# A change to a kernel

A Trainium2 kernel in raw Bass. Each change is traced through the code before it is run; then its result is given, and at the end why.

## The inputs

The reference program's inputs, by name, type and shape:

~~~text
x: float32 [50000, 128]
src: int32 [12500]
dst: int32 [12500]
edge_attr_128: float32 [12500, 128]
L0_gnn_u: float32 [1, 16]
L0_gnn_W1: float32 [272, 128]
L0_gnn_b1: float32 [128]
L0_gnn_g1: float32 [128]
L0_gnn_be1: float32 [128]
L0_gnn_W2: float32 [128, 128]
L0_gnn_b2: float32 [128]
L0_gnn_g2: float32 [128]
L0_gnn_be2: float32 [128]
L0_gnn_W3: float32 [128, 128]
L0_gnn_b3: float32 [128]
L1_gnn_W_l0: float32 [128, 128]
L1_gnn_b_l0: float32 [128]
L1_gnn_W_r0: float32 [128, 128]
L1_gnn_W_l1: float32 [128, 128]
L1_gnn_b_l1: float32 [128]
L1_gnn_W_r1: float32 [128, 128]
~~~

## The kernel

This version passes the check below. Parts that the changes do not touch are left out, as marked.

~~~python
from contextlib import ExitStack
import concourse.bass as bass
from concourse import mybir
F32 = mybir.dt.float32
BF16 = mybir.dt.bfloat16
I32 = mybir.dt.int32
ALU = mybir.AluOpType
ACT = mybir.ActivationFunctionType
P = 128
J = 4
G = P * J
F = 128
U = 6
LN_EPS = 1e-5
NORM_EPS = 1e-12
class Schedule:
    def __init__(self, kinds):
        self.kinds = kinds
    def kind(self, n):
        return self.kinds[n] if 0 <= n < len(self.kinds) else None
    def upto(self, n, *which):
        which = which or ("node", "tail", "edge")
        return sum(k in which for k in self.kinds[:max(n + 1, 0)])
class Place:
    APART = (mybir.EngineType.Pool, mybir.EngineType.SP)
    passed = None
    def __init__(self, i, turns=1, reg=None):
        self.i, self.turns, self.reg = i, turns, reg
    def value(self, f):
        a = f(self.i)
        if self.reg is None:
            return a
        step = f(self.i + U) - a
        assert all(f(self.i + U * t) == a + step * t for t in range(self.turns))
        return a + self.reg * step if step else a
    def wait(self, eng, sem, f, apart=False):
        if f(self.i) > 0:
            eng.wait_ge(sem, self.value(f))
            if self.reg is not None and (apart or eng.engine in self.APART):
                eng.sem_inc(self.passed, 1)
        else:
            assert f(self.i + U * (self.turns - 1)) <= 0
    def idle(self, eng):
        if self.reg is not None:
            eng.sem_inc(self.passed, 1)
        return eng.drain()
def run_phase(eng, sched, depth, body):
    length = len(sched.kinds) + depth
    blocks = -(-length // U)
    def pattern(b):
        return [sched.kind(n) for n in range(b * U - depth, b * U + U)]
    b = 0
    while b < blocks:
        e = b + 1
        if b * U - depth >= U:
            while e < blocks and pattern(e) == pattern(b) and (e + 1) * U <= len(sched.kinds):
                e += 1
        if e - b >= 2:
            with eng.Fori(0, e - b) as turn:
                for u in range(U):
                    body(Place(b * U + u, e - b, turn))
        else:
            e = b + 1
            for i in range(b * U, min(e * U, length)):
                body(Place(i))
        b = e
def build(nc, A, out, debug=None):
    N = A["x"].shape[0]
    E = A["src"].shape[0]
    NG = N // G
    TAIL = (N - NG * G) // J
    assert (N - NG * G) % J == 0 and E % J == 0
    EG = -(-E // G)
    SLOTS = EG * G
    ETAIL = (E - (EG - 1) * G) // J
    H = -(-N // P)
    ROWS = N + SLOTS
    D_U = A["L0_gnn_u"].shape[1]
# ... lines 79 to 84 left out
    DEPTH1, DEPTH2 = 8, 5
    with ExitStack() as ctx:
        def sb(name, shape, dt=F32):
            return ctx.enter_context(nc.sbuf_tensor(name, shape, dt))
        def ps(name, shape):
            return ctx.enter_context(nc.psum_tensor(name, shape, F32))
        def sem(name):
            return ctx.enter_context(nc.semaphore(name))
        x1_table = nc.dram_tensor("x1_table", [ROWS, F], F32, kind="Internal").ap()
        h1_table = nc.dram_tensor("h1_table", [ROWS, F], F32, kind="Internal").ap()
        def node_rows(table, k):
            return table[0:NG * G].rearrange("(g p j) f -> g p (j f)", p=P, j=J)[k]
        def tail_rows(table):
            return table[NG * G:N].rearrange("(p j) f -> p (j f)", j=J)
        def edge_rows(table, k):
            return table[N:ROWS].rearrange("(g p j) f -> g p (j f)", p=P, j=J)[k]
        wbuf = sb("wbuf", [P, 8, F])
        w1x, w1e, w2c, w3c, wr0, wl0, wr1, wl1 = [wbuf[:, i, :] for i in range(8)]
        xg = sb("xg", [P, 6, J, F])
# ... lines 104 to 115 left out
        identity = sb("identity", [P, P])
# ... lines 117 to 123 left out
        row_idx = sb("row_idx", [P, EG, J], I32)
        out_idx = sb("out_idx", [P, EG, J], I32)
        same = sb("same", [P, SLOTS], BF16)
        inv_count = sb("inv_count", [P, SLOTS])
# ... lines 128 to 130 left out
        idx_now = sb("idx_now", [P, 2, J], I32)
# ... lines 132 to 146 left out
        ea = sb("ea", [P, 2, J, F])
        aggT = sb("aggT", [P, 2, G])
        r2 = sb("r2", [P, 2, G])
        v3 = sb("v3", [P, 2, J, F])
        x1 = sb("x1", [P, 3, J, F])
        x1T = sb("x1T", [P, 2, G])
        rows = sb("rows", [P, 3, J, F])
# ... lines 154 to 166 left out
        bn6 = sb("bn6", [P, 2, J, 6])
        bn2 = sb("bn2", [P, 2, J, 2])
# ... lines 169 to 172 left out
        bank = [ps(f"bank{i}", [P, G]) for i in range(8)]
        Place.passed = sem("passed")
# ... lines 175 to 185 left out
        with nc.Block() as block:
            @block.sync
            def _(sp):
                sp.dma_start(raw[:, 0, :], A["L0_gnn_W2"]).then_inc(w_in[0], 16)
                sp.dma_start(raw[:, 1, :], A["L0_gnn_W3"]).then_inc(w_in[0], 16)
                for i, name in enumerate(["L1_gnn_W_r0", "L1_gnn_W_l0", "L1_gnn_W_r1", "L1_gnn_W_l1"]):
                    sp.dma_start(raw[:, 2 + i, :], A[name]).then_inc(w_in[0], 16)
                sp.dma_start(w1x, A["L0_gnn_W1"][0:F, :]).then_inc(w_in[0], 16)
                sp.dma_start(w1e, A["L0_gnn_W1"][F:2 * F, :]).then_inc(w_in[0], 16)
                sp.dma_start(w1u[:, :], A["L0_gnn_W1"][2 * F:2 * F + D_U, :]).then_inc(w_in[0], 16)
                sp.dma_start(u_col[:, :], A["L0_gnn_u"].rearrange("a d -> d a")).then_inc(w_in[0], 16)
                for i, name in enumerate(["b1", "g1", "be1", "g2", "be2"]):
                    sp.dma_start(cols[:, i:i + 1], A["L0_gnn_" + name].rearrange("(d a) -> d a", a=1)).then_inc(w_in[0], 16)
                for i, name in enumerate(["b2", "b3"]):
                    row = A["L0_gnn_" + name].rearrange("(a d) -> a d", a=1)
                    sp.dma_start(brow[:, i, :], row.to_broadcast([P, F])).then_inc(w_in[0], 16)
                for i, name in enumerate(["b_l0", "b_l1"]):
                    row = A["L1_gnn_" + name].rearrange("(a d) -> a d", a=1)
                    sp.dma_start(bl_wide[0:96, i, :], row.to_broadcast([96, F])).then_inc(w_in[0], 16)
                sp.wait_ge(consts, 1)
                whole = (EG - 1) * G
                for sbuf, name in ((src_c, "src"), (dst_c, "dst")):
                    sp.dma_start(sbuf[:, 0:EG - 1, :], A[name][0:whole].rearrange("(g p j) -> p g j", p=P, j=J)).then_inc(dst_in, 16)
                    sp.dma_start(sbuf[0:ETAIL, EG - 1, :], A[name][whole:E].rearrange("(p j) -> p j", j=J)).then_inc(dst_in, 16)
                sp.dma_start(next_c[:, 0:EG - 1, :], A["dst"][1:whole + 1].rearrange("(g p j) -> p g j", p=P, j=J)).then_inc(dst_in, 16)
                sp.dma_start(next_c[0:ETAIL - 1, EG - 1, :], A["dst"][whole + 1:E - J + 1].rearrange("(p j) -> p j", j=J)).then_inc(dst_in, 16)
                sp.dma_start(next_c[ETAIL - 1:ETAIL, EG - 1, 0:J - 1], A["dst"][E - J + 1:E].rearrange("(p j) -> p j", p=1)).then_inc(dst_in, 16)
            W_LOADS = 16 * (6 + 4 + 5 + 2 + 2)
            @block.gpsimd
            def _(pool):
                nc.gpsimd.memset(src_c[:, :, :], 0)
                nc.gpsimd.memset(dst_c[:, :, :], -1)
                nc.gpsimd.memset(dst_row[:, 0, 0:1], -2)
                nc.gpsimd.memset(next_c[:, :, :], -1).then_inc(prep_p, 1)
                pool.wait_ge(prep_p, 1)
                nc.gpsimd.iota(int_c[:, :, :], pattern=[[G, EG], [1, J]], base=1, channel_multiplier=J).then_inc(consts, 1)
                nc.gpsimd.memset(identity[:, :], 0.0).then_inc(prep_p, 1)
                nc.gpsimd.memset(centre[:, :], -1.0 / F).then_inc(prep_p, 1)
                pool.wait_ge(prep_p, 3)
                nc.gpsimd.affine_select(out=identity[:, :], in_=identity[:, :], compare_op=ALU.not_equal, fill=1.0,
                                        base=0, pattern=[[-1, P]], channel_multiplier=1).then_inc(consts, 1)
                nc.gpsimd.affine_select(out=centre[:, :], in_=centre[:, :], compare_op=ALU.not_equal, fill=1.0 - 1.0 / F,
                                        base=0, pattern=[[-1, P]], channel_multiplier=1).then_inc(consts, 1)
                nc.gpsimd.iota(iota_hi[:, :], pattern=[[1, H]], base=0, channel_multiplier=0,
                               allow_small_or_imprecise_dtypes=True).then_inc(consts, 1)
                nc.gpsimd.iota(iota_lo[:, :], pattern=[[1, P]], base=0, channel_multiplier=0,
                               allow_small_or_imprecise_dtypes=True).then_inc(consts, 1)
                nc.gpsimd.iota(iota_p[:, :], pattern=[[0, 1]], base=0, channel_multiplier=1,
                               allow_small_or_imprecise_dtypes=True).then_inc(consts, 1)
                nc.gpsimd.memset(ones3[:, :], 1.0).then_inc(consts, 1)
                nc.gpsimd.memset(avg[:, :], 1.0 / F).then_inc(consts, 1)
                nc.gpsimd.memset(bl_rows[:, :, :], 0.0).then_inc(consts, 1)
            CONSTS = 9
            @block.tensor
            def _(pe):
                pe.wait_ge(consts, CONSTS)
                pe.wait_ge(w_in[0], W_LOADS)
                for i in range(4):
                    pe.transpose(bank[0][:, i * F:(i + 1) * F], raw[:, 2 + i, :], identity[:, :])
                pe.matmul(bank[1][:, 0:1], w1u[:, :], u_col[:, :], start=True, stop=True)
                pe.wait_ge(prep_v, 2)
                pe.matmul(bank[2][:, 0:F], centre[:, :], scaled[:, 0, :], start=True, stop=True)
                pe.matmul(bank[2][:, F:2 * F], centre[:, :], scaled[:, 1, :], start=True, stop=True)
                pe.matmul(bank[3][:, 0:F], be_wide[:, 0, :], raw[:, 0, :], start=True, stop=True)
                pe.matmul(bank[3][:, F:2 * F], be_wide[:, 1, :], raw[:, 1, :], start=True, stop=True).then_inc(prep_p, 1)
            @block.vector
            def _(dve):
                links = [0]
                def link(ins):
                    links[0] += 1
                    ins.then_inc(chain, 1)
                    dve.wait_ge(chain, links[0])
                V = nc.vector
# ... lines 259 to 302 left out
        S = phase1
# ... lines 304 to 318 left out
        NODES = ("node", "tail")
        TABLE = 64
        L1 = len(S.kinds)
        def loaded1(n):
            return 16 * sum(S.kind(m) in NODES for m in range(n % 6, n + 1, 6))
        def rounds1(i):
            return i - 1
        def stat_rounds1(i):
            return min(i, L1 + 3) - 1
        def stored1(n, ring, kinds=("node", "tail", "edge")):
            return 16 * sum(S.kind(m) in kinds for m in range(n % ring, n + 1, ring)) if n >= 0 else 0
        def row_of(list_, first, size):
            return list_.rearrange("(a e) -> a e", a=1)[:, bass.ds(first, size)].to_broadcast([P, size])
        with nc.Block() as block:
# ... lines 333 to 486 left out
            def _(act):
                def body(at):
                    if at.i >= 2:
                        at.wait(act, var_done, rounds1)
                        nc.scalar.activation(std[:, at.i % 2, :], var[:, at.i % 2, :], ACT.Sqrt).then_inc(std_done, 1)
                    n = at.i - 1
                    if S.kind(n) is not None:
                        at.wait(act, pe_b, lambda i: i)
                        at.wait(act, pe_c, lambda i: i - 2)
                        nc.scalar.activation(r1[:, n % 2, :], bank[1][:, :], ACT.Relu, bias=c1).then_inc(r1_done, 1)
                    n = at.i - 3
                    if S.kind(n) is not None:
                        at.wait(act, pe_d, lambda i: i - 2)
                        at.wait(act, pe_e, lambda i: i - 4)
                        nc.scalar.activation(r2[:, n % 2, :], bank[3][:, :], ACT.Relu).then_inc(r2_done, 1)
                    n = at.i
                    if S.kind(n) is not None:
                        at.wait(act, pe_a, lambda i: i + 1)
                        at.wait(act, pe_b, lambda i: i - 1)
                        nc.scalar.copy(xT[:, n % 2, :], bank[0][:, :]).then_inc(xT_done, 1)
                    n = at.i - 6
                    if S.kind(n) in NODES:
                        at.wait(act, pe_f, lambda i: S.upto(i - 6, *NODES))
                        at.wait(act, pe_g, lambda i: S.upto(i - 8, *NODES))
                        nc.scalar.copy(x1T[:, n % 2, :], bank[5][:, :]).then_inc(x1T_done, 1)
                    n = at.i - 7
                    if S.kind(n) in NODES:
                        at.wait(act, pe_g, lambda i: S.upto(i - 7, *NODES))
                        at.wait(act, ssq_done, lambda i: J * S.upto(i - 8, *NODES))
                        at.wait(act, var_done, lambda i: rounds1(i - 1))
                        for j in range(J):
                            nc.scalar.activation(junk[:, j, :], bank[6][:, j * F:(j + 1) * F], ACT.Square,
                                                 accum_out=ssq[:, n % 2, j:j + 1]).then_inc(ssq_done, 1)
                run_phase(act, S, DEPTH1, body)
            @block.vector
            def _(dve):
                V = nc.vector
                def body(at):
# ... lines 525 to 594 left out
                    if S.kind(n) is not None:
                        at.wait(dve, pe_f, lambda i: S.upto(i - 8, *NODES))
                        at.wait(dve, x1_out[n % 3], lambda i: stored1(i - 8, 3))
                        for j in range(J):
                            ins = V.tensor_scalar(x1[:, n % 3, j, :], v3[:, n % 2, j, :], bn2[:, n % 2, j, 0:1],
                                                  inv[:, par, 8 + j:9 + j], ALU.subtract, ALU.mult)
                        ins.then_inc(x1_done, 1)
                    n = at.i - 4
                    if S.kind(n) is not None:
                        at.wait(dve, v3_done, lambda i: i - 3)
                        for j in range(J):
                            ins = V.bn_stats(bn6[:, n % 2, j, :], v3[:, n % 2, j, :])
                        ins.then_inc(bn6_done, 1)
                        at.wait(dve, bn6_done, lambda i: i - 3, apart=True)
                        for j in range(J):
                            ins = V.bn_aggr(bn2[:, n % 2, j, :], bn6[:, n % 2, j, :])
                        ins.then_inc(bn2_done, 1)
                    if S.kind(at.i) == "edge":
                        g = at.value(lambda i: S.upto(i, "edge") - 1)
                        first = at.value(lambda i: (S.upto(i, "edge") - 1) * G)
                        at.wait(dve, inv_count_done, lambda i: S.upto(i, "edge") - 2)
                        V.tensor_tensor_scan(count[:, e, :], same[:, bass.ds(first, G)], ones[:, :],
                                             0.0 if at.i < 3 else count[:, 1 - e, G - 1:G], ALU.mult, ALU.add).then_inc(count_done, 1)
                        at.wait(dve, src_row_in[e], lambda i: 16 * ((S.upto(i, "edge") + 1) // 2))
                        at.wait(dve, hot_src_done, lambda i: S.upto(i, "edge") - 1)
                        V.tensor_scalar(src_low[:, :], src_row[:, e, :], P - 1, None, ALU.bitwise_and).then_inc(low_done, 1)
                        at.wait(dve, count_done, lambda i: S.upto(i, "edge"))
                        V.reciprocal(inv_count[:, bass.ds(first, G)], count[:, e, :]).then_inc(inv_count_done, 1)
                        at.wait(dve, low_done, lambda i: S.upto(i, "edge"))
                        V.tensor_scalar(hot_src[:, bass.ds(first, G)], src_low[:, :], iota_p[:, 0:1], None, ALU.is_equal).then_inc(hot_src_done, 1)
                        at.wait(dve, table_part, lambda i: S.upto(i, "edge") - 1)
                        for j in range(J):
# ... lines 627 to 629 left out
                            ins = V.tensor_scalar(hot_lo[:, j, 1, :], iota_lo[:, :], dst_lo[:, g, j:j + 1], e_low[:, g, j:j + 1],
                                                  ALU.is_equal, ALU.mult)
                        ins.then_inc(hot_ready, 1)
                run_phase(dve, S, DEPTH1, body)
            @block.gpsimd
            def _(pool):
                Q = nc.gpsimd
                def body(at):
                    n = at.i - 1
                    if S.kind(n) is not None:
                        at.wait(pool, r1_done, lambda i: i)
                        at.wait(pool, pe_c, lambda i: i - 2)
                        Q.tensor_tensor(sq1[:, n % 2, :], r1[:, n % 2, :], r1[:, n % 2, :], ALU.mult).then_inc(sq1_done, 1)
                    n = at.i - 3
                    if S.kind(n) is not None:
                        at.wait(pool, r2_done, lambda i: i - 2)
                        at.wait(pool, pe_e, lambda i: i - 4)
                        Q.tensor_tensor(sq2[:, n % 2, :], r2[:, n % 2, :], r2[:, n % 2, :], ALU.mult).then_inc(sq2_done, 1)
                    n = at.i - 1
                    if S.kind(n) is not None:
                        at.wait(pool, pe_a, lambda i: i)
                        Q.tensor_tensor(xg[:, n % 6], xg[:, n % 6], bias3[:, :, :], ALU.add).then_inc(xb_done, 1)
                    n = at.i + 1
                    if S.kind(n) == "edge":
                        at.wait(pool, v3_done, lambda i: i - 4)
                        k = at.value(lambda i: S.upto(i + 1, "edge") - 1)
                        e = (n % 6) // 3
                        Q.tensor_copy(idx_now[:, e, :], x_idx[:, k, :]).then_inc(x_idx_now, 1)
                        at.wait(pool, x_idx_now, lambda i: S.upto(i + 1, "edge"))
                        for j in range(J):
                            Q.indirect_dma_start(out=xg[:, n % 6, j, :], out_offset=None, in_=A["x"],
                                                 in_offset=bass.IndirectOffsetOnAxis(ap=idx_now[:, e, j:j + 1], axis=0),
                                                 bounds_check=N - 1, oob_is_err=False).then_inc(xd_in[e], 16)
                run_phase(pool, S, DEPTH1, body)
        link_s = sem("link_s")
        RING = 4
        with nc.Block() as block:
            @block.tensor
            def _(pe):
                pe.wait_ge(table_copied, 1)
                for t in range(SLOTS // P):
                    g, j = divmod(t, J)
                    if t >= RING:
                        pe.wait_ge(selected, t - RING + 1)
                    q = hot_src[:, g * G:(g + 1) * G].rearrange("p (i j) -> p j i", j=J)[:, j, :]
                    for part in range(2):
                        mm = pe.matmul(bank[t % RING][:, 0:H], q, slot_table[:, part, :], start=(part == 0), stop=(part == 1))
                    mm.then_inc(looked_up, 1)
            @block.vector
            def _(dve):
                V = nc.vector
                links = [0]
                def link(ins):
                    links[0] += 1
                    ins.then_inc(link_s, 1)
                    dve.wait_ge(link_s, links[0])
                link(V.tensor_copy(slot_int[:, 0, :], slot_sum[:, :]))
                link(V.tensor_scalar(slot_int[:, 1, :], slot_int[:, 0, :], P - 1, None, ALU.bitwise_and))
                link(V.tensor_scalar(slot_int[:, 0, :], slot_int[:, 0, :], -P, None, ALU.bitwise_and))
                V.tensor_copy(slot_table[:, :, :], slot_int[:, :, :]).then_inc(table_copied, 1)
                for t in range(SLOTS // P):
                    g, j = divmod(t, J)
                    dve.wait_ge(looked_up, t + 1)
                    if t >= 2:
                        dve.wait_ge(selected, t - 1)
                    V.scalar_tensor_tensor(out=entries[:, t % 2, :], in0=iota_hi[:, :], scalar=src_hi[:, g, j:j + 1],
                                           in1=bank[t % RING][:, 0:H], op0=ALU.is_equal, op1=ALU.mult,
                                           accum_out=found[:, g, j:j + 1]).then_inc(selected, 1)
                dve.wait_ge(selected, SLOTS // P)
                link(V.tensor_scalar(fsel[:, 0], found[:, :, :], 0.0, None, ALU.is_gt))
                link(V.tensor_tensor(fsel[:, 1], found[:, :, :], src_f, ALU.subtract))
                link(V.tensor_scalar(fsel[:, 1], fsel[:, 1], float(N - 1), None, ALU.add))
                link(V.tensor_tensor(fsel[:, 1], fsel[:, 1], fsel[:, 0], ALU.mult))
                link(V.tensor_tensor(fsel[:, 1], fsel[:, 1], src_f, ALU.add))
                link(V.tensor_copy(row_idx[:, :, :], fsel[:, 1]))
        scattered = sem("scattered")
        def sage_phase(S, name, first_node, wr_e, wl_e, bias_e, res_e):
            LS = len(S.kinds)
# ... lines 708 to 717 left out
            ALL = ("node", "tail", "edge")
            FULL = ALL if res_e else NODES
            def up(n, *k):
                return S.upto(n, *k)
            def in_slot(n, ring, kinds, w=lambda k: 16):
                return sum(w(S.kind(m)) for m in range(n % ring, n + 1, ring) if S.kind(m) in kinds) if n >= 0 else 0
            STORED = NODES if res_e else ALL
            with nc.Block() as block:
                @block.sync
                def _(sp):
                    def body(at):
                        n = at.i
                        k = S.kind(n)
                        if k in ALL:
                            at.wait(sp, turned, lambda i: up(i - 3))
                            dst = rows[:, n % 3].rearrange("p j f -> p (j f)")
                            dst2 = xg[:, n % 6].rearrange("p j f -> p (j f)")
                            if k in FULL:
                                at.wait(sp, sum_done, lambda i: up(i - 6, *FULL))
                            if k == "edge":
                                g = at.value(lambda i: up(i, "edge") - 1)
                                sp.dma_start(dst, edge_rows(table, g)).then_inc(rin[n % 3], 16)
                                if res_e:
                                    sp.dma_start(dst2, edge_rows(x1_table, g)).then_inc(xin[n % 6], 16)
                            elif k == "tail":
                                sp.dma_start(dst[0:TAIL], tail_rows(h1_table)).then_inc(rin[n % 3], 16)
                                sp.dma_start(dst2[0:TAIL], tail_rows(x1_table)).then_inc(xin[n % 6], 16)
                            else:
                                g = at.value(lambda i: first_node + up(i, "node") - 1)
                                sp.dma_start(dst, node_rows(h1_table, g)).then_inc(rin[n % 3], 16)
                                sp.dma_start(dst2, node_rows(x1_table, g)).then_inc(xin[n % 6], 16)
                        n = at.i - 5
                        k = S.kind(n)
                        if k in NODES:
                            at.wait(sp, fin_done, lambda i: up(i - 5, *FULL))
                            of = x1[:, n % 3].rearrange("p j f -> p (j f)")
                            if k == "tail":
                                sp.dma_start(tail_rows(out), of[0:TAIL]).then_inc(stored[n % 3], 16)
                            else:
                                g = at.value(lambda i: first_node + up(i - 5, "node") - 1)
                                sp.dma_start(node_rows(out, g), of).then_inc(stored[n % 3], 16)
                        elif k == "edge" and not res_e:
                            at.wait(sp, u_done, lambda i: up(i - 5))
                            g = at.value(lambda i: up(i - 5, "edge") - 1)
                            sp.dma_start(edge_rows(h1_table, g), z2[:, (n % 6) // 3].rearrange("p j f -> p (j f)")).then_inc(stored[n % 3], 16)
                    run_phase(sp, S, DEPTH2, body)
                    for s in range(3):
                        last = max(n for n in range(LS) if n % 3 == s)
                        sp.wait_ge(stored[s], in_slot(last, 3, STORED))
                @block.tensor
                def _(pe):
                    def body(at):
                        n = at.i
                        k = S.kind(n)
                        if k in ALL:
                            at.wait(pe, rin[n % 3], lambda i: in_slot(i, 3, ALL))
                            at.wait(pe, rT_done, lambda i: up(i - 2))
                            for j in range(J):
                                mm = pe.transpose(bank[n % 2][:, j * F:(j + 1) * F], rows[:, n % 3, j, :], identity[:, :])
                            mm.then_inc(turned, 1)
                        if k == "edge":
                            e = (n % 6) // 3
                            at.wait(pe, msg_in[e], lambda i: 16 * J * ((up(i, "edge") + 1) // 2))
                            at.wait(pe, ag_done, lambda i: up(i, "edge") - 1)
                            for j in range(J):
                                mm = pe.transpose(bank[2][:, :].rearrange("p (i j) -> p j i", j=J)[:, j, :], ea[:, e, j, :], identity[:, :])
                            mm.then_inc(msg_turned, 1)
                        n = at.i - 1
                        k = S.kind(n)
                        if k in ALL:
                            edge = k == "edge"
                            zb = bank[4 + n % 2]
                            at.wait(pe, rT_done, lambda i: up(i - 1))
                            at.wait(pe, u_done, lambda i: up(i - 3))
                            if edge:
                                at.wait(pe, mean_done, lambda i: up(i - 1, "edge"))
                            b = bias_e if edge else 1
                            for j in range(J):
                                pe.matmul(zb[:, j * F:(j + 1) * F], ones3[:, :], bl_rows[:, b], start=True, stop=False)
                                mm = pe.matmul(zb[:, j * F:(j + 1) * F], x1T[:, n % 2, j * F:(j + 1) * F], wr_e if edge else wr1,
                                               start=False, stop=not edge)
                                if edge:
                                    mm = pe.matmul(zb[:, j * F:(j + 1) * F], r2[:, (n % 6) // 3, j * F:(j + 1) * F], wl_e,
                                                   start=False, stop=True)
                            mm.then_inc(z_ready, 1)
                    run_phase(pe, S, DEPTH2, body)
                @block.scalar
                def _(act):
                    def body(at):
                        if at.i >= 2:
                            at.wait(act, vr_done, rounds1)
                            nc.scalar.activation(std[:, at.i % 2, 0:8], var[:, at.i % 2, 0:8], ACT.Sqrt).then_inc(sd_done, 1)
                        n = at.i
                        if S.kind(n) in ALL:
                            at.wait(act, turned, lambda i: up(i))
                            at.wait(act, z_ready, lambda i: up(i - 2))
                            nc.scalar.copy(x1T[:, n % 2, :], bank[n % 2][:, :]).then_inc(rT_done, 1)
                        n = at.i - 1
                        if S.kind(n) in ALL:
                            at.wait(act, z_ready, lambda i: up(i - 1))
                            at.wait(act, ss_done, lambda i: J * up(i - 2))
                            at.wait(act, vr_done, lambda i: rounds1(i - 1))
                            for j in range(J):
                                nc.scalar.activation(junk[:, j, :], bank[4 + n % 2][:, j * F:(j + 1) * F], ACT.Square,
                                                     accum_out=ssq[:, n % 2, j:j + 1]).then_inc(ss_done, 1)
                        n = at.i - 4
                        if S.kind(n) in FULL:
                            at.wait(act, iv_done, rounds1)
                            at.wait(act, stored[n % 3], lambda i: in_slot(i - 7, 3, STORED))
                            to = x1[:, n % 3]
                            if S.kind(n) == "edge":
                                to = results[:, at.value(lambda i: up(i - 4, "edge") - 1)]
                            for j in range(J):
                                ins = nc.scalar.activation(to[:, j, :], v3[:, n % 2, j, :], ACT.Identity,
                                                           bias=nmean[:, at.i % 2, j:j + 1], scale=inv[:, at.i % 2, 4 + j:5 + j])
                            ins.then_inc(fin_done, 1)
                    run_phase(act, S, DEPTH2, body)
                @block.vector
                def _(dve):
                    V = nc.vector
                    def body(at):
                        par = at.i % 2
                        if at.i >= 2:
                            if S.kind(at.i - 4) in FULL:
                                at.wait(dve, b2, lambda i: up(i - 4, *FULL))
                                V.tensor_scalar(var[:, par, 4:8], bn2[:, (at.i - 4) % 2, :, 1], LN_EPS, None, ALU.add)
                            if S.kind(at.i - 2) in ALL:
                                at.wait(dve, ss_done, lambda i: J * up(i - 2))
                                V.tensor_scalar(var[:, par, 0:4], ssq[:, (at.i - 2) % 2, :], NORM_EPS * NORM_EPS, None,
                                                ALU.max).then_inc(vr_done, 1)
                            else:
                                at.idle(dve).then_inc(vr_done, 1)
                        if S.kind(at.i) == "edge":
                            e = (at.i % 6) // 3
                            at.wait(dve, msg_turned, lambda i: up(i, "edge"))
                            at.wait(dve, mean_done, lambda i: up(i, "edge") - 1)
                            first = at.value(lambda i: (up(i, "edge") - 1) * G)
                            V.tensor_tensor_scan(aggT[:, e, :], same[:, bass.ds(first, G)], bank[2][:, :],
                                                 0.0 if at.i < 3 else aggT[:, 1 - e, G - 1:G], ALU.mult, ALU.add).then_inc(ag_done, 1)
                            at.wait(dve, z_ready, lambda i: up(i - 6))
                            at.wait(dve, ag_done, lambda i: up(i, "edge"))
                            V.tensor_tensor(r2[:, e, :].rearrange("p (j i) -> p j i", j=J),
                                            aggT[:, e, :].rearrange("p (i j) -> p j i", j=J),
                                            inv_count[:, bass.ds(first, G)].rearrange("p (i j) -> p j i", j=J), ALU.mult).then_inc(mean_done, 1)
                        if at.i >= 2:
                            at.wait(dve, sd_done, rounds1)
                            V.reciprocal(inv[:, par, 0:8], std[:, par, 0:8]).then_inc(iv_half, 1)
                            dve.wait_ge(iv_half, at.value(lambda i: i - 1 + iv_base[name]))
                            if S.kind(at.i - 4) in FULL:
                                V.scalar_tensor_tensor(out=nmean[:, par, :], in0=bn2[:, (at.i - 4) % 2, :, 0], scalar=-1.0,
                                                       in1=inv[:, par, 4:8], op0=ALU.mult, op1=ALU.mult).then_inc(iv_done, 1)
                            else:
                                at.idle(dve).then_inc(iv_done, 1)
                        n = at.i - 2
                        if S.kind(n) in ALL:
                            full = S.kind(n) in FULL
                            u = v3[:, n % 2] if full else z2[:, (n % 6) // 3]
                            if full:
                                at.wait(dve, fin_done, lambda i: up(i - 4, *FULL))
                            else:
                                at.wait(dve, stored[n % 3], lambda i: in_slot(i - 8, 3, STORED))
                            for j in range(J):
                                ins = V.tensor_scalar(u[:, j, :], bank[4 + n % 2][:, j * F:(j + 1) * F], 0.0,
                                                      inv[:, par, j:j + 1], ALU.max, ALU.mult)
                            ins.then_inc(u_done, 1)
                        n = at.i - 3
                        if S.kind(n) in FULL:
                            at.wait(dve, sum_done, lambda i: up(i - 3, *FULL))
                            for j in range(J):
                                ins = V.bn_stats(bn6[:, n % 2, j, :], v3[:, n % 2, j, :])
                            ins.then_inc(b6, 1)
                            at.wait(dve, b6, lambda i: up(i - 3, *FULL), apart=True)
                            for j in range(J):
                                ins = V.bn_aggr(bn2[:, n % 2, j, :], bn6[:, n % 2, j, :])
                            ins.then_inc(b2, 1)
                    run_phase(dve, S, DEPTH2, body)
                @block.gpsimd
                def _(pool):
                    Q = nc.gpsimd
                    def body(at):
                        n = at.i
                        if S.kind(n) == "edge":
                            e = (n % 6) // 3
                            g = at.value(lambda i: up(i, "edge") - 1)
                            at.wait(pool, msg_turned, lambda i: up(i, "edge") - 2)
                            Q.tensor_copy(idx_now[:, e, :], row_idx[:, g, :]).then_inc(idx_copied, 1)
                            at.wait(pool, idx_copied, lambda i: up(i, "edge"))
                            for j in range(J):
                                Q.indirect_dma_start(out=ea[:, e, j, :], out_offset=None, in_=table,
                                                     in_offset=bass.IndirectOffsetOnAxis(ap=idx_now[:, e, j:j + 1], axis=0),
                                                     bounds_check=ROWS - 1, oob_is_err=False).then_inc(msg_in[e], 16)
                        n = at.i - 2
                        if S.kind(n) in FULL:
                            at.wait(pool, u_done, lambda i: up(i - 2))
                            at.wait(pool, xin[n % 6], lambda i: in_slot(i - 2, 6, FULL))
                            Q.tensor_tensor(v3[:, n % 2], v3[:, n % 2], xg[:, n % 6], ALU.add).then_inc(sum_done, 1)
                    run_phase(pool, S, DEPTH2, body)
                    if res_e:
                        pool.wait_ge(fin_done, up(LS, *FULL))
                        for s in range(3):
                            last = max(n for n in range(LS) if n % 3 == s)
                            pool.wait_ge(stored[s], in_slot(last, 3, STORED))
                        for g in range(EG):
                            for j in range(J):
                                Q.indirect_dma_start(out=out, out_offset=bass.IndirectOffsetOnAxis(ap=out_idx[:, g, j:j + 1], axis=0),
                                                     in_=results[:, g, j, :], in_offset=None,
                                                     bounds_check=N - 1, oob_is_err=False).then_inc(scattered, 16)
                        pool.wait_ge(scattered, 16 * J * EG)
        iv_half = sem("inv_half")
        iv_base = {"p2": 0, "p3": len(phase2.kinds) + DEPTH2 - 2}
        sage_phase(phase2, "p2", 0, wr0, wl0, 0, False)
        sage_phase(phase3, "p3", half, wr1, wl1, 1, True)
_INS = ['x', 'src', 'dst', 'edge_attr_128', 'L0_gnn_u', 'L0_gnn_W1', 'L0_gnn_b1', 'L0_gnn_g1', 'L0_gnn_be1', 'L0_gnn_W2',
        'L0_gnn_b2', 'L0_gnn_g2', 'L0_gnn_be2', 'L0_gnn_W3', 'L0_gnn_b3', 'L1_gnn_W_l0', 'L1_gnn_b_l0', 'L1_gnn_W_r0',
        'L1_gnn_W_l1', 'L1_gnn_b_l1', 'L1_gnn_W_r1']
def kernel(**inputs):
# ... lines 934 to 939 left out
    for name in _INS:
        a = _np.ascontiguousarray(inputs[name])
        arrays[f"in_{name}_dram"] = a
        args[name] = nc.dram_tensor(f"in_{name}_dram", a.shape, _mybir.dt.from_np(a.dtype), kind="ExternalInput").ap()
    out = nc.dram_tensor("out_0_dram", arrays["in_x_dram"].shape, _mybir.dt.float32, kind="ExternalOutput").ap()
# ... lines 945 to 948 left out
~~~

## The check

Each version is built for the chip and then run in the instruction-level simulator with its race detector on. The run must end, and the outputs must be finite and agree with the reference within bounds. A version can fail by a data race, a semaphore race, a deadlock, NaN or inf, wrong values, a read of memory that it has not written, or a refusal by the build. The simulator fills memory that was never written with NaN and refuses most reads of bytes that still belong to an earlier tile.

## Change 1, to the kernel above

~~~diff
--- before.py
+++ after.py
@@ -722,6 +722,7 @@
             def in_slot(n, ring, kinds, w=lambda k: 16):
                 return sum(w(S.kind(m)) for m in range(n % ring, n + 1, ring) if S.kind(m) in kinds) if n >= 0 else 0
             STORED = NODES if res_e else ALL
+            STORE = 6
             with nc.Block() as block:
                 @block.sync
                 def _(sp):
@@ -733,7 +734,7 @@
                             dst = rows[:, n % 3].rearrange("p j f -> p (j f)")
                             dst2 = xg[:, n % 6].rearrange("p j f -> p (j f)")
                             if k in FULL:
-                                at.wait(sp, sum_done, lambda i: up(i - 6, *FULL))
+                                at.wait(sp, fin_done, lambda i: up(i - 6, *FULL))
                             if k == "edge":
                                 g = at.value(lambda i: up(i, "edge") - 1)
                                 sp.dma_start(dst, edge_rows(table, g)).then_inc(rin[n % 3], 16)
@@ -746,42 +747,27 @@
                                 g = at.value(lambda i: first_node + up(i, "node") - 1)
                                 sp.dma_start(dst, node_rows(h1_table, g)).then_inc(rin[n % 3], 16)
                                 sp.dma_start(dst2, node_rows(x1_table, g)).then_inc(xin[n % 6], 16)
-                        n = at.i - 5
+                        n = at.i - STORE
                         k = S.kind(n)
                         if k in NODES:
-                            at.wait(sp, fin_done, lambda i: up(i - 5, *FULL))
+                            at.wait(sp, fin_done, lambda i: up(i - STORE, *FULL))
                             of = x1[:, n % 3].rearrange("p j f -> p (j f)")
                             if k == "tail":
                                 sp.dma_start(tail_rows(out), of[0:TAIL]).then_inc(stored[n % 3], 16)
                             else:
-                                g = at.value(lambda i: first_node + up(i - 5, "node") - 1)
+                                g = at.value(lambda i: first_node + up(i - STORE, "node") - 1)
                                 sp.dma_start(node_rows(out, g), of).then_inc(stored[n % 3], 16)
                         elif k == "edge" and not res_e:
-                            at.wait(sp, u_done, lambda i: up(i - 5))
-                            g = at.value(lambda i: up(i - 5, "edge") - 1)
+                            at.wait(sp, u_done, lambda i: up(i - STORE))
+                            g = at.value(lambda i: up(i - STORE, "edge") - 1)
                             sp.dma_start(edge_rows(h1_table, g), z2[:, (n % 6) // 3].rearrange("p j f -> p (j f)")).then_inc(stored[n % 3], 16)
-                    run_phase(sp, S, DEPTH2, body)
+                    run_phase(sp, S, DEPTH2 + 1, body)
                     for s in range(3):
                         last = max(n for n in range(LS) if n % 3 == s)
                         sp.wait_ge(stored[s], in_slot(last, 3, STORED))
                 @block.tensor
                 def _(pe):
                     def body(at):
-                        n = at.i
-                        k = S.kind(n)
-                        if k in ALL:
-                            at.wait(pe, rin[n % 3], lambda i: in_slot(i, 3, ALL))
-                            at.wait(pe, rT_done, lambda i: up(i - 2))
-                            for j in range(J):
-                                mm = pe.transpose(bank[n % 2][:, j * F:(j + 1) * F], rows[:, n % 3, j, :], identity[:, :])
-                            mm.then_inc(turned, 1)
-                        if k == "edge":
-                            e = (n % 6) // 3
-                            at.wait(pe, msg_in[e], lambda i: 16 * J * ((up(i, "edge") + 1) // 2))
-                            at.wait(pe, ag_done, lambda i: up(i, "edge") - 1)
-                            for j in range(J):
-                                mm = pe.transpose(bank[2][:, :].rearrange("p (i j) -> p j i", j=J)[:, j, :], ea[:, e, j, :], identity[:, :])
-                            mm.then_inc(msg_turned, 1)
                         n = at.i - 1
                         k = S.kind(n)
                         if k in ALL:
@@ -800,6 +786,21 @@
                                     mm = pe.matmul(zb[:, j * F:(j + 1) * F], r2[:, (n % 6) // 3, j * F:(j + 1) * F], wl_e,
                                                    start=False, stop=True)
                             mm.then_inc(z_ready, 1)
+                        n = at.i
+                        k = S.kind(n)
+                        if k in ALL:
+                            at.wait(pe, rin[n % 3], lambda i: in_slot(i, 3, ALL))
+                            at.wait(pe, rT_done, lambda i: up(i - 2))
+                            for j in range(J):
+                                mm = pe.transpose(bank[n % 2][:, j * F:(j + 1) * F], rows[:, n % 3, j, :], identity[:, :])
+                            mm.then_inc(turned, 1)
+                        if k == "edge":
+                            e = (n % 6) // 3
+                            at.wait(pe, msg_in[e], lambda i: 16 * J * ((up(i, "edge") + 1) // 2))
+                            at.wait(pe, ag_done, lambda i: up(i, "edge") - 1)
+                            for j in range(J):
+                                mm = pe.transpose(bank[2][:, :].rearrange("p (i j) -> p j i", j=J)[:, j, :], ea[:, e, j, :], identity[:, :])
+                            mm.then_inc(msg_turned, 1)
                     run_phase(pe, S, DEPTH2, body)
                 @block.scalar
                 def _(act):
@@ -807,11 +808,6 @@
                         if at.i >= 2:
                             at.wait(act, vr_done, rounds1)
                             nc.scalar.activation(std[:, at.i % 2, 0:8], var[:, at.i % 2, 0:8], ACT.Sqrt).then_inc(sd_done, 1)
-                        n = at.i
-                        if S.kind(n) in ALL:
-                            at.wait(act, turned, lambda i: up(i))
-                            at.wait(act, z_ready, lambda i: up(i - 2))
-                            nc.scalar.copy(x1T[:, n % 2, :], bank[n % 2][:, :]).then_inc(rT_done, 1)
                         n = at.i - 1
                         if S.kind(n) in ALL:
                             at.wait(act, z_ready, lambda i: up(i - 1))
@@ -820,6 +816,11 @@
                             for j in range(J):
                                 nc.scalar.activation(junk[:, j, :], bank[4 + n % 2][:, j * F:(j + 1) * F], ACT.Square,
                                                      accum_out=ssq[:, n % 2, j:j + 1]).then_inc(ss_done, 1)
+                        n = at.i
+                        if S.kind(n) in ALL:
+                            at.wait(act, turned, lambda i: up(i))
+                            at.wait(act, z_ready, lambda i: up(i - 2))
+                            nc.scalar.copy(x1T[:, n % 2, :], bank[n % 2][:, :]).then_inc(rT_done, 1)
                         n = at.i - 4
                         if S.kind(n) in FULL:
                             at.wait(act, iv_done, rounds1)
@@ -828,7 +829,7 @@
                             if S.kind(n) == "edge":
                                 to = results[:, at.value(lambda i: up(i - 4, "edge") - 1)]
                             for j in range(J):
-                                ins = nc.scalar.activation(to[:, j, :], v3[:, n % 2, j, :], ACT.Identity,
+                                ins = nc.scalar.activation(to[:, j, :], xg[:, n % 6, j, :], ACT.Identity,
                                                            bias=nmean[:, at.i % 2, j:j + 1], scale=inv[:, at.i % 2, 4 + j:5 + j])
                             ins.then_inc(fin_done, 1)
                     run_phase(act, S, DEPTH2, body)
@@ -847,18 +848,16 @@
                                                 ALU.max).then_inc(vr_done, 1)
                             else:
                                 at.idle(dve).then_inc(vr_done, 1)
-                        if S.kind(at.i) == "edge":
-                            e = (at.i % 6) // 3
-                            at.wait(dve, msg_turned, lambda i: up(i, "edge"))
-                            at.wait(dve, mean_done, lambda i: up(i, "edge") - 1)
-                            first = at.value(lambda i: (up(i, "edge") - 1) * G)
-                            V.tensor_tensor_scan(aggT[:, e, :], same[:, bass.ds(first, G)], bank[2][:, :],
-                                                 0.0 if at.i < 3 else aggT[:, 1 - e, G - 1:G], ALU.mult, ALU.add).then_inc(ag_done, 1)
-                            at.wait(dve, z_ready, lambda i: up(i - 6))
-                            at.wait(dve, ag_done, lambda i: up(i, "edge"))
-                            V.tensor_tensor(r2[:, e, :].rearrange("p (j i) -> p j i", j=J),
-                                            aggT[:, e, :].rearrange("p (i j) -> p j i", j=J),
-                                            inv_count[:, bass.ds(first, G)].rearrange("p (i j) -> p j i", j=J), ALU.mult).then_inc(mean_done, 1)
+                        n = at.i - 3
+                        if S.kind(n) in FULL:
+                            at.wait(dve, sum_done, lambda i: up(i - 3, *FULL))
+                            for j in range(J):
+                                ins = V.bn_stats(bn6[:, n % 2, j, :], xg[:, n % 6, j, :])
+                            ins.then_inc(b6, 1)
+                            at.wait(dve, b6, lambda i: up(i - 3, *FULL), apart=True)
+                            for j in range(J):
+                                ins = V.bn_aggr(bn2[:, n % 2, j, :], bn6[:, n % 2, j, :])
+                            ins.then_inc(b2, 1)
                         if at.i >= 2:
                             at.wait(dve, sd_done, rounds1)
                             V.reciprocal(inv[:, par, 0:8], std[:, par, 0:8]).then_inc(iv_half, 1)
@@ -873,44 +872,55 @@
                             full = S.kind(n) in FULL
                             u = v3[:, n % 2] if full else z2[:, (n % 6) // 3]
                             if full:
-                                at.wait(dve, fin_done, lambda i: up(i - 4, *FULL))
+                                at.wait(dve, sum_done, lambda i: up(i - 4, *FULL))
                             else:
                                 at.wait(dve, stored[n % 3], lambda i: in_slot(i - 8, 3, STORED))
                             for j in range(J):
                                 ins = V.tensor_scalar(u[:, j, :], bank[4 + n % 2][:, j * F:(j + 1) * F], 0.0,
                                                       inv[:, par, j:j + 1], ALU.max, ALU.mult)
                             ins.then_inc(u_done, 1)
-                        n = at.i - 3
-                        if S.kind(n) in FULL:
-                            at.wait(dve, sum_done, lambda i: up(i - 3, *FULL))
-                            for j in range(J):
-                                ins = V.bn_stats(bn6[:, n % 2, j, :], v3[:, n % 2, j, :])
-                            ins.then_inc(b6, 1)
-                            at.wait(dve, b6, lambda i: up(i - 3, *FULL), apart=True)
-                            for j in range(J):
-                                ins = V.bn_aggr(bn2[:, n % 2, j, :], bn6[:, n % 2, j, :])
-                            ins.then_inc(b2, 1)
+                        if S.kind(at.i) == "edge":
+                            e = (at.i % 6) // 3
+                            at.wait(dve, msg_turned, lambda i: up(i, "edge"))
+                            at.wait(dve, mean_done, lambda i: up(i, "edge") - 1)
+                            first = at.value(lambda i: (up(i, "edge") - 1) * G)
+                            V.tensor_tensor_scan(aggT[:, e, :], same[:, bass.ds(first, G)], bank[2][:, :],
+                                                 0.0 if at.i < 3 else aggT[:, 1 - e, G - 1:G], ALU.mult, ALU.add).then_inc(ag_done, 1)
+                            at.wait(dve, z_ready, lambda i: up(i - 6))
+                            at.wait(dve, ag_done, lambda i: up(i, "edge"))
+                            V.tensor_tensor(r2[:, e, :].rearrange("p (j i) -> p j i", j=J),
+                                            aggT[:, e, :].rearrange("p (i j) -> p j i", j=J),
+                                            inv_count[:, bass.ds(first, G)].rearrange("p (i j) -> p j i", j=J), ALU.mult).then_inc(mean_done, 1)
                     run_phase(dve, S, DEPTH2, body)
                 @block.gpsimd
                 def _(pool):
                     Q = nc.gpsimd
+                    def indices(at, ahead):
+                        e = ((at.i + ahead) % 6) // 3
+                        g = at.value(lambda i: up(i + ahead, "edge") - 1)
+                        at.wait(pool, msg_turned, lambda i: up(i + ahead, "edge") - 2)
+                        Q.tensor_copy(idx_now[:, e, :], row_idx[:, g, :]).then_inc(idx_copied, 1)
+                        at.wait(pool, idx_copied, lambda i: up(i + ahead, "edge"))
+                    def gather(n, part):
+                        e = (n % 6) // 3
+                        for j in (2 * part, 2 * part + 1):
+                            Q.indirect_dma_start(out=ea[:, e, j, :], out_offset=None, in_=table,
+                                                 in_offset=bass.IndirectOffsetOnAxis(ap=idx_now[:, e, j:j + 1], axis=0),
+                                                 bounds_check=ROWS - 1, oob_is_err=False).then_inc(msg_in[e], 16)
                     def body(at):
-                        n = at.i
-                        if S.kind(n) == "edge":
-                            e = (n % 6) // 3
-                            g = at.value(lambda i: up(i, "edge") - 1)
-                            at.wait(pool, msg_turned, lambda i: up(i, "edge") - 2)
-                            Q.tensor_copy(idx_now[:, e, :], row_idx[:, g, :]).then_inc(idx_copied, 1)
-                            at.wait(pool, idx_copied, lambda i: up(i, "edge"))
-                            for j in range(J):
-                                Q.indirect_dma_start(out=ea[:, e, j, :], out_offset=None, in_=table,
-                                                     in_offset=bass.IndirectOffsetOnAxis(ap=idx_now[:, e, j:j + 1], axis=0),
-                                                     bounds_check=ROWS - 1, oob_is_err=False).then_inc(msg_in[e], 16)
                         n = at.i - 2
                         if S.kind(n) in FULL:
                             at.wait(pool, u_done, lambda i: up(i - 2))
                             at.wait(pool, xin[n % 6], lambda i: in_slot(i - 2, 6, FULL))
-                            Q.tensor_tensor(v3[:, n % 2], v3[:, n % 2], xg[:, n % 6], ALU.add).then_inc(sum_done, 1)
+                            Q.tensor_tensor(xg[:, n % 6], v3[:, n % 2], xg[:, n % 6], ALU.add).then_inc(sum_done, 1)
+                        if at.i % 3 == 0 and S.kind(at.i + 5) == "edge":
+                            indices(at, 5)
+                            gather(at.i + 5, 0)
+                        if at.i % 3 == 1 and S.kind(at.i + 4) == "edge":
+                            gather(at.i + 4, 1)
+                    indices(Place(0), 2)
+                    gather(2, 0)
+                    gather(2, 1)
                     run_phase(pool, S, DEPTH2, body)
                     if res_e:
                         pool.wait_ge(fin_done, up(LS, *FULL))
~~~

### Trace

1. Hunks in diff order.
 - `STORE = 6`: a Python constant in `sage_phase`.
 - SP load: the `xg[:, n % 6]` guard moves from `sum_done` to `fin_done`, count `up(i - 6, *FULL)`.
 - SP store: runs at `i - 6` instead of `i - 5`, with depth `DEPTH2 + 1`; touches `x1`, `z2`, `stored`.
 - PE: matmuls of `i - 1` now precede transposes of `i`; banks 0, 1, 2, 4, 5.
 - ACT: Square of `i - 1` precedes the copy to `x1T`; the final Identity reads `xg[:, n % 6]` instead of `v3`.
 - DVE: `bn_stats`/`bn_aggr` move up and read `xg`; the `v3` guard becomes `sum_done`; the edge scan and mean move to the end.
 - Pool: the sum goes into `xg`; gathers are issued 5 and 4 rounds ahead in two halves, with a prologue for edge 2; touches `idx_now`, `ea`, `msg_in`, `idx_copied`.

2. Who writes and reads `xg` for n = 6? SP loads it in round 6, waiting for `fin_done` up to n = 0. Pool in round 8 waits `u_done` and `xin[0]`, then adds in place. DVE in round 9 waits `sum_done` and runs `bn_stats`. ACT in round 10 waits `iv_done` and reads `xg`. The old occupant n = 0 was read by DVE in round 3 and ACT in round 4. DVE waits `b6` before `bn_aggr`, and `iv_done` of round 4 follows, so `fin_done` for n = 0 covers both readers. The line `at.wait(sp, fin_done, lambda i: up(i - 6, *FULL))` closes the reload. In-place same-shape fp32 `tensor_tensor` on Pool stays in SBUF, which is legal for that engine.

3. Is `v3` free when DVE overwrites it? In round i it writes n = i - 2; slot `n % 2` last held i - 4. Its only remaining reader is the Pool sum, and `sum_done` up to i - 4 covers it. `bn_stats` and Identity no longer touch `v3`.

4. The removed `fin_done` wait also protected other buffers. DVE in round i + 2 rewrites `inv` and `nmean` of that parity, read by ACT's Identity in round i. Before `reciprocal` DVE waits `at.wait(dve, sd_done, rounds1)`, met by Sqrt of round i + 2, which stands after Identity of round i on ACT. The Trainium skill states that ACT's queue is strict FIFO, so Sqrt starts later; completion increments come from that same pipeline in turn. The rewrite has this edge. For `bn2`, the entry of n = i - 5 is read by DVE for `nmean` in round i - 1, and DVE's wait for `b6` stands before the aggregation of n = i - 3 in round i. ACT reads no `bn2`.

5. Stores. `x1[n % 3]` for n = i - 4 waits `in_slot(i - 7, ...)`. Node i - 7 is stored by SP in round i - 1, whose waits are `turned` up to i - 4 and `fin_done` up to i - 7. None depends on ACT in round i. For `z2`, DVE in round i writes n = i - 2 after `stored` up to i - 8; that store is in SP round i - 2. The last store sits in round LS + 5, and length LS + 6 reaches it. The final `sp.wait_ge(stored[s], ...)` still matches.

6. Does the reordering form a cycle? PE round i waits for `rT_done` up to i - 1 (ACT round i - 1), `u_done` up to i - 3 (DVE round i - 1) and `mean_done` up to i - 1 (the end of DVE round i - 1). That mean needs `msg_turned` from PE round i - 1. ACT round i then takes `z_ready` up to i - 1, PE's first block, and `turned` up to i, its second. DVE's first waits use `ss_done` up to i - 2 from ACT round i - 1; `sd_done` of round i needs, beside ACT's round i - 1, only DVE's own earlier `vr_done`. `bn_stats` needs the Pool sum of round i - 1, whose `u_done` came in DVE round i - 1. The edge scan, now last, needs PE round i, which never waits for that scan. No loop closes.

7. PSUM. Banks 0 and 1 are reused after `rT_done` up to i - 2; banks 4 and 5 after `u_done` up to i - 3, which follows `ss_done` and so the Square read. Bank 2 waits `ag_done` for the previous edge. The bank rule of the Trainium skill, two engines never at once on one bank and quadrant, holds through these waits.

8. Gathers. Prologue: `indices(Place(0), 2)` gives e = 0, g = 0 if position 2 is the first edge; the `msg_turned` target is -1, so none is issued, and `idx_copied` waits for 1. Both halves add 64 to `msg_in[0]`. Round 0 prepares edge 5: e = 1, g = 1, `idx_copied` 2; round 1 finishes it. Round 3 prepares edge 8: e = 0, wait `msg_turned` >= 1, so edge 2 has left `ea[:, 0]`; round 4 adds the second half. PE asks for 64 on edge 2 and 128 on edge 8. A middle round 15 prepares edge 20 (the seventh), waiting for five turned, the last being edge 14 in PE round 14. The refill follows that turn, so counts of successive uses of `msg_in[e]` do not mix.

9. Do the edges sit where the new tests look? The tests demand positions 2 modulo 3. The deciding lines 79 to 84, with the kinds, are left out. `e = (n % 6) // 3` and `0.0 if at.i < 3` require one edge per group of three, but they do not alone show which position.

10. Lookahead and `run_phase`. `pattern(b)` ends at `b * U + U - 1`, yet round `b * U + 3` asks about `b * U + 8`, in the following block. With 30 positions and edges to 29 in a uniform pattern, blocks 2 to 4 would fold into a loop of three turns. Then `g` from round 15 uses counts at 20, 26 and 32: 7, 9 and 10 edges. The equality in `assert all(...)` would break there and building would stop. With 33 positions, position 32 is an edge and counts 7, 9, 11 pass. A tail or change of kind in the last block also ends the loop earlier. The kinds and half are unseen, so this remains a conditional risk.

11. Other index hazards: `idx_now[:, e]` is rewritten only after the `msg_turned` wait, which follows completion of all four gathers using it. The second half may still read it one round later; the next same-slot copy comes six rounds later. Phase 3 gathers `h1_table` only in its own block, after the preceding block's SP waited for all stores.

12. Forecast. The printed edges are all ordered and the counts agree. The riskiest new access is the `xg` reload after in-place summing; the SP `fin_done` wait closes it. The one live danger is the folded Pool loop looking past its last block, a build refusal that would come first if the hidden schedule ends uniformly on an even number of edges. Nothing printed establishes that, so a pass is more likely, with limited confidence.

Verdict before the run: it passes the check (chance of passing: 62 in 100).

### Result

The version failed with a semaphore race.

~~~text
SemaphoreRace: DVE (I-10412) waits for semaphore $203 p2_stored2 >= 368, which can be met by SP (I-9040) (incremented it to 368) and also by SP (I-9046) (incremented it to 384): on hardware the wait may pass after either.
~~~

## Trying a fix

DVE's wait on `p2_stored2` for 368 counts 23 stores; SP's increment to 384 is store 24. With edges likely at 2 modulo 3, these are positions 68 and 71, and DVE waits in round 76 before writing `z2` for 74. SP issues store 71 in round 77 after `u_done` for 71, which comes from DVE round 73. No load follows there, and nothing makes it await store 68 or DVE's wait. `STORE = 6` moved store 68 behind load 74, while the scan moved after `iv_done` likely removed the indirect ordering through `msg_turned`. A repair can order each edge store after the previous store of its slot. Waiting on SP covers every round; node stores already inherit this through ACT's `stored` wait and `fin_done`.

~~~diff
--- before.py
+++ after.py
@@ -760,4 +760,5 @@
                         elif k == "edge" and not res_e:
                             at.wait(sp, u_done, lambda i: up(i - STORE))
+                            at.wait(sp, stored[n % 3], lambda i: in_slot(i - STORE - 3, 3, STORED))
                             g = at.value(lambda i: up(i - STORE, "edge") - 1)
                             sp.dma_start(edge_rows(h1_table, g), z2[:, (n % 6) // 3].rearrange("p j f -> p (j f)")).then_inc(stored[n % 3], 16)
~~~

SP can issue store 71 only after `p2_stored2` reaches 368, so the increment to 384 is ordered after those that DVE's wait counts. The new wait concerns a DMA issued three rounds earlier by SP itself, so it adds no cycle. Its count grows evenly in a folded loop, and is zero for the first edge. The remaining risk is a fault in phase 3, which the stop in phase 2 may have hidden. Chance of passing: 83 in 100.

The patched version passed the check.

The run confirms that awaiting the slot's previous edge store suffices; the patched version was not run on a chip. It cures the fault, giving up overlap of successive edge stores of one slot and holding SP's later loads behind that wait. A `z2` release signal awaited by SP would be another place. The positions, and "No load follows there", rest on left-out kinds. The "indirect ordering through `msg_turned`" was not tested by any run.

## Why change 1 failed

By the Trainium skill, DMA completion is not FIFO per issuing engine, so two in-flight DMAs on one semaphore can fill each other's count. A chip is exposed too: DVE could overwrite `z2` while the older store reads it (not run). Before, store n - 3 preceded load n + 3; that load's count, through `turned`, ACT's copy and `fin_done`, likely protected store n. Why earlier rounds went unreported is not shown.

The trace in hindsight. Step 5 went wrong. It says "DVE in round i writes n = i - 2 after `stored` up to i - 8; that store is in SP round i - 2". The round is right, but the step took the count as proof of which store had finished. It never asked whether the store of i - 5, on the same `stored[n % 3]`, could be in flight before DVE's wait passed. Following that store's `u_done` back to DVE round i - 3 reaches only the store of i - 11.

Step 8 did ask about mixed counts, but only for `msg_in[e]`. Step 12's "The printed edges are all ordered" is therefore false. The build refusal raised in step 10 did not occur; the patched version leaves that Pool lookahead unchanged and built.

To carry over. When a change moves DMAs that share a semaphore, or moves the work that ordered them, check every wait on it. An increment that the wait does not count does no harm if it is ordered after the wait, or after the increments that the wait counts. A count that names the right store is not enough.
